# A change to a kernel

A Trainium2 kernel in raw Bass for eight cores. Each change is traced through the code before it is run; then its result is given, and at the end why.

## The inputs

The reference program's inputs, by name, type and shape, before any split over the cores:

~~~text
L0_attn_x: float32 [8, 2048, 1024]
L0_attn_Wq: float32 [1024, 1024]
L0_attn_Wk: float32 [1024, 1024]
L0_attn_Wv: float32 [1024, 1024]
L0_attn_Wo: float32 [1024, 1024]
L0_attn_gamma: float32 [1024]
L0_attn_beta: float32 [1024]
L0_attn_Wg1: float32 [1024, 64]
L0_attn_Wg2: float32 [64, 1024]
L0_ffn_W: float32 [1024, 1024]
L0_ffn_b: float32 [1024]
L0_ffn_lora_down: float32 [4, 100]
L0_ffn_lora_up: float32 [50, 4]
L0_ffn_down_aux: float32 [100, 1024]
L0_ffn_up_aux: float32 [1024, 50]
~~~

## The kernel

This version passes the check below. Parts that the changes do not touch are left out, as marked.

~~~python
import numpy as np
import ml_dtypes
import concourse.bass as bass
import concourse.mybir as mybir
from concourse.bass_utils import run_bass_kernel_spmd
F32 = mybir.dt.float32
BF16 = mybir.dt.bfloat16
I32 = mybir.dt.int32
AF = mybir.ActivationFunctionType
ALU = mybir.AluOpType
T = 2048
E = 1024
H = 16
DH = 64
CH = 128
NCH = T // CH
NPAIR = H // 2
NTILE = T // 128
TB = 256
NB = T // TB
EPS = 1e-5
NRING = 8
WQ, WK, WV, WF, WO = range(5)
BF = np.dtype(ml_dtypes.bfloat16)
def A(ten, row0, col0, dims, rowcount=None):
    stride = ten.shape[1]
    if rowcount is None:
        rowcount = ten.shape[0] - row0
    return bass.AP(ten, row0 * stride + col0, [[stride, rowcount]] + list(dims))
def _build_slopes(n):
    def po2(m):
        start = 2.0 ** (-(2.0 ** (-(np.log2(m) - 3))))
        return [start * start ** i for i in range(m)]
    if np.log2(n).is_integer():
        return po2(n)
    closest = 2 ** int(np.floor(np.log2(n)))
    return po2(closest) + _build_slopes(2 * closest)[0::2][: n - closest]
# ... lines 38 to 65 left out
        lamcb=lamcb.astype(BF), identb=np.eye(128, dtype=BF))
def block_steps(b, fill):
    g, h, t = 2 * b, 2 * b + 1, 2 * b + 4
    at = {i: [] for i in range(-1, 20)}
    after_o = max(fill.index(("O", b - 1, 3)), 7)
    after_f = fill.index(("F", b, 3))
    at[-1] += [("t1", b), ("s", g, 0)]
    at[0] += [("s", g, 1), ("kt", g)]
    if b == 1:
        at[1] += [("nt", 1)]
        at[3] += [("gd", b, 0)]
        at[4] += [("gd", b, 1)]
    else:
        at[1] += [("gd", b, 0)]
        at[3] += [("gd", b, 1)]
    at[2] += [("qkv", g), ("sv", g), ("kvm", g), ("ost", g), ("kvd", g + 1)]
    if b == 1:
        at[2] += [("y", 1)]
    at[4] += [("qh", h)]
    at[5] += [("no", g)]
    at[after_o] += [("nt", g), ("s", h, 0)]
    at[after_o + 1] += [("s", h, 1), ("kt", h), ("y", g)]
    at[after_o + 2] += [("qkv", h), ("sv", h), ("kvm", h), ("ost", h), ("kvd", h + 1)]
    if t < NTILE:
        at[5] += [("xst", t)]
        at[6] += [("xn", t), ("xst", t + 1)]
        at[8] += [("xn", t + 1)]
        at[max(after_f + 1, 9)] += [("xt", t)]
        at[max(after_f + 2, 12)] += [("xt", t + 1)]
    last = max(after_o + 5, 13)
    at[last] += [("no", h), ("qh", g + 2)]
    at[last + 1] += [("nt", h)]
    at[last + 3] += [("y", h)]
    s = list(at[-1])
    for i, u in enumerate(fill):
        s.append(u)
        s += at[i]
    return s
def four(kind, b):
    return [(kind, b, u) for u in range(4)]
def make_steps():
    s = [("xst", 0), ("xst", 1), ("xn", 0), ("xt", 0), ("xst", 2), ("xn", 1), ("xt", 1), ("xst", 3),
         ("xn", 2), ("xn", 3)]
    s += [("st", WQ, 0, 0), ("st", WQ, 1, 0), ("xt", 2), ("st", WQ, 2, 0), ("st", WQ, 3, 0),
          ("xt", 3), ("st", WQ, 4, 0), ("st", WQ, 0, 1), ("st", WQ, 1, 1), ("st", WQ, 5, 0),
          ("st", WQ, 2, 1), ("st", WQ, 3, 1), ("st", WQ, 6, 0), ("st", WQ, 4, 1), ("st", WQ, 5, 1),
          ("st", WQ, 7, 0), ("st", WQ, 6, 1), ("st", WQ, 7, 1)]
    for w, b in ((WK, 0), (WK, 1), (WV, 0)):
        s += [("st", w, k, b) for k in range(8)]
    s += [("small",), ("lp", 0), ("lp", 1), ("t1", 0), ("qh", 0), ("kvd", 0), ("s", 0, 0),
          ("V", 1, 0), ("lm", 0), ("lm", 1), ("s", 0, 1), ("kt", 0), ("V", 1, 1), ("gd", 0, 0),
          ("qkv", 0), ("sv", 0), ("kvm", 0), ("ost", 0), ("kvd", 1), ("qh", 1), ("wf", 0, 0),
          ("wf", 0, 1), ("V", 1, 2), ("gd", 0, 1), ("wf", 1, 0), ("wf", 1, 1), ("V", 1, 3),
          ("s", 1, 0), ("no", 0), ("wf", 2, 0), ("wf", 2, 1), ("wf", 3, 0), ("wf", 3, 1), ("s", 1, 1),
          ("kt", 1), ("wf", 4, 0), ("wf", 4, 1), ("nt", 0), ("qkv", 1), ("sv", 1), ("kvm", 1),
          ("ost", 1), ("kvd", 2), ("qh", 2), ("wf", 5, 0), ("wf", 5, 1), ("y", 0), ("wf", 6, 0),
          ("wf", 6, 1), ("wf", 7, 0), ("wf", 7, 1), ("xst", 4), ("no", 1), ("xn", 4), ("F", 0, 0),
          ("xst", 5), ("F", 0, 1), ("xn", 5), ("F", 0, 2), ("F", 0, 3), ("xt", 4), ("xt", 5)]
    s += [("cast", WO, k) for k in range(8)]
    s += block_steps(1, four("Q", 2) + four("K", 2) + four("O", 0) + four("F", 1) + four("V", 2))
    for b in range(2, NB - 1):
        s += block_steps(b, four("O", b - 1) + four("F", b) + four("Q", b + 1) + four("K", b + 1)
                         + four("V", b + 1))
    b = NB - 1
    g, h = 2 * b, 2 * b + 1
    s += [("t1", b), ("s", g, 0), ("O", b - 1, 0), ("s", g, 1), ("kt", g), ("qkv", g), ("gd", b, 0),
          ("O", b - 1, 1), ("gd", b, 1), ("sv", g), ("kvm", g), ("qh", h), ("ost", g), ("s", h, 0),
          ("O", b - 1, 2), ("s", h, 1), ("O", b - 1, 3), ("no", g), ("F", b, 0), ("qkv", h),
          ("sv", h), ("ost", h), ("nt", g), ("F", b, 1), ("F", b, 2), ("y", g), ("no", h),
          ("F", b, 3), ("nt", h), ("OL", 0, 0), ("OL", 0, 1), ("y", h), ("OL", 1, 0), ("OL", 1, 1)]
    return s
def build():
    nc = bass.Bass("TRN2", target_bir_lowering=False)
    dx = nc.dram_tensor("x", [T, E], F32, kind="ExternalInput").ap()
    dxt = nc.dram_tensor("xt", [NB * 128, 2048], F32, kind="ExternalInput").ap()
    dws = [nc.dram_tensor(n, [E, E], F32, kind="ExternalInput").ap()
           for n in ("wq", "wk", "wv", "wt", "wo")]
    dwg1 = nc.dram_tensor("wg1", [128, 512], F32, kind="ExternalInput").ap()
    dwg2 = nc.dram_tensor("wg2", [128, 512], F32, kind="ExternalInput").ap()
    dcol = nc.dram_tensor("cols", [128, 24], F32, kind="ExternalInput").ap()
    dldown = nc.dram_tensor("ldownt", [100, 4], F32, kind="ExternalInput").ap()
    dlup = nc.dram_tensor("lupt", [4, 50], F32, kind="ExternalInput").ap()
    ddaux = nc.dram_tensor("daux", [100, E], F32, kind="ExternalInput").ap()
    duaux = nc.dram_tensor("uauxt", [50, E], F32, kind="ExternalInput").ap()
    dmaskt = nc.dram_tensor("maskt", [128, H * CH], BF16, kind="ExternalInput").ap()
    dlamqb = nc.dram_tensor("lamqb", [128, 1024], BF16, kind="ExternalInput").ap()
    dlamkb = nc.dram_tensor("lamkb", [128, 1024], BF16, kind="ExternalInput").ap()
    dlamcb = nc.dram_tensor("lamcb", [128, 512], BF16, kind="ExternalInput").ap()
    didb = nc.dram_tensor("identb", [128, 128], BF16, kind="ExternalInput").ap()
    dy = nc.dram_tensor("y", [NB * 128, 2048], F32, kind="ExternalOutput").ap()
    cur = 16768
    off = {}
    def mk(name, shape, dt, at=None):
        nonlocal cur
        size = shape[1] * (2 if dt == BF16 else 4)
        if at is None:
            cur = (cur + 63) // 64 * 64
            at = cur
            cur += size
        off[name] = at
        return nc.alloc_sbuf_tensor_at(name, shape, dt, offset=at)
    WS = [mk(n, [128, 8192], BF16) for n in ("WQ", "WK", "WV", "WF", "WO")]
    WG1 = mk("WG1", [128, 1024], BF16)
    WG2 = mk("WG2", [128, 512], BF16)
    RING = [mk(f"RING{i}", [128, 1024], F32) for i in range(NRING)]
    XN = [mk(f"XN{i}", [128, 1024], BF16) for i in range(2)]
    XNT = [mk(f"XNT{i}", [128, 2048], BF16) for i in range(2)]
    QT = [mk(f"QT{i}", [128, 2048], BF16) for i in range(2)]
    KT = [mk(f"KT{i}", [128, 2048], BF16) for i in range(2)]
    VO = [mk(f"VO{i}", [128, 2048], BF16) for i in range(2)]
    G = mk("G", [128, 2048], BF16)
    TH = mk("TH", [128, 2048], F32)
    UN = mk("UN", [128, 1024], BF16)
    YT = mk("YT", [128, 2048], BF16)
    SAB = mk("SAB", [128, 2048], BF16)
    QH = [mk(f"QH{i}", [128, 1024], BF16) for i in range(2)]
    KTM = mk("KTM", [128, 1024], BF16)
    KVS = [mk(f"KVS{i}", [128, 512], BF16) for i in range(2)]
    KVD = mk("KVD", [128, 512], BF16)
    ON = mk("ON", [128, 1024], BF16)
    SG = [mk(f"SG{i}", [128, 512], F32) for i in range(2)]
    MASKT = mk("MASKT", [128, 2048], BF16)
    LAMQB = mk("LAMQB", [128, 1024], BF16)
    LAMKB = mk("LAMKB", [128, 1024], BF16)
    LAMCB = mk("LAMCB", [128, 512], BF16)
    IDB = mk("IDB", [128, 128], BF16)
    T1 = mk("T1", [128, 256], BF16)
    COLS = mk("COLS", [128, 24], F32)
    HALF = mk("HALF", [128, 16], F32)
    BSX = [mk(f"BSX{i}", [128, 12], F32) for i in range(2)]
    BSO = [mk(f"BSO{i}", [128, 12], F32) for i in range(2)]
    MVX = [mk(f"MVX{i}", [128, 2], F32) for i in range(2)]
    RSX = [mk(f"RSX{i}", [128, 1], F32) for i in range(2)]
    MVO = [mk(f"MVO{i}", [128, 2], F32) for i in range(2)]
    RSO = [mk(f"RSO{i}", [128, 2], F32) for i in range(2)]
    VEX = [mk(f"VEX{i}", [128, 1], F32) for i in range(2)]
    VEO = [mk(f"VEO{i}", [128, 1], F32) for i in range(2)]
    EXPO = mk("EXPO", [128, 1], F32)
    LUPB = mk("LUPB", [4, 50], BF16)
    LDB = mk("LDB", [100, 4], BF16)
    LUPL = mk("LUPL", [4, 50], F32)
    LDL = mk("LDL", [100, 4], F32)
# ... lines 208 to 210 left out
    DAUXL = mk("DAUXL", [100, 1024], F32, at=off["SG0"])
    UAUXL = mk("UAUXL", [50, 1024], F32, at=off["TH"] + 4096)
    DAUXB = mk("DAUXB", [100, 1024], BF16, at=off["YT"])
    LPB = mk("LPB", [4, 1024], BF16, at=off["YT"] + 2048)
    UAUXB = mk("UAUXB", [50, 1024], BF16, at=off["G"])
    LMB = mk("LMB", [50, 1024], BF16, at=off["G"] + 2048)
    PR = [nc.alloc_psum_tensor(f"pr{i}", [128, 512], F32) for i in range(4)]
    PS = nc.alloc_psum_tensor("ps", [128, 1024], F32)
    PO = nc.alloc_psum_tensor("po", [128, 1024], F32)
    BANK = [PR[0][:], PR[1][:], PS[:, 0:512], PS[:, 512:1024],
            PR[2][:], PR[3][:], PO[:, 0:512], PO[:, 512:1024]]
    def sem(name):
        return nc.alloc_semaphore(name)
# ... lines 224 to 226 left out
    s_id = sem("ident_loaded")
# ... lines 228 to 244 left out
    s_u = sem("unit_summed")
    s_ua = sem("unit_stored_act")
    s_ud = sem("unit_stored_dve")
# ... lines 248 to 259 left out
    s_un = sem("o_affine")
    s_y = sem("y_ready")
    s_res = sem("residual_added")
    STEPS = make_steps()
    LOADS = [("x", t) for t in range(4)]
    LOADS += [("w", w, k) for w in (WQ, WK, WV, WF) for k in range(8)]
    LOADS += [("x", 4), ("x", 5)]
    LOADS += [("w", WO, k) for k in range(8)]
    for b in range(NB):
# ... lines 269 to 271 left out
    RPOS = {e: n for n, e in enumerate(LOADS)}
    def loaded(e):
        return s_ring[RPOS[e] % NRING], 16 * (RPOS[e] // NRING + 1)
    def slot(e):
        return RING[RPOS[e] % NRING]
    TURNS = []
    for st in STEPS:
        if st[0] in ("Q", "K", "V", "F", "O", "OL", "lp", "lm", "wf", "t1", "xt", "kt", "nt", "kvm"):
            TURNS.append(st)
        elif st[0] == "gd":
            TURNS += [st + (0,), st + (1,)]
    TURN = {u: n for n, u in enumerate(TURNS)}
    OTHER = {"xt": s_xte, "kt": s_ktm, "nt": s_un, "kvm": s_kv}
    SUM, EMPTIED = {}, {}
    na, nd, nu = 20, 0, 20
    for u in TURNS:
        if u[0] in OTHER:
            EMPTIED[u] = (OTHER[u[0]], u[1] + 1)
            continue
        nu += 1
        SUM[u] = nu
        if u[0] in ("O", "OL", "wf"):
            nd += 1
            EMPTIED[u] = (s_ud, nd)
        else:
            na += 1
            EMPTIED[u] = (s_ua, na)
    def bank(u):
        return PR[TURN[u] % 4]
    def bank16(u):
        return PR[TURN[u] % 4][:].bitcast(BF16)
    def summed(u):
        return s_u, SUM[u]
    def bank_free(u):
        n = TURN[u]
        return EMPTIED[TURNS[n - 4]] if n >= 8 else (s_ua, (17, 18, 13, 14)[n % 4])
    def stored(kind, b, u):
        if (kind in "QK" and b < 2) or (kind, b) == ("V", 0):
            return s_ua, 8 * "QKV".index(kind) + 4 * b + u + 1
        return EMPTIED[(kind, b, u)]
    CASTS = [(w, k) for w in (WQ, WK, WV, WO) for k in range(8)]
    def cast_done(w, k):
        return s_cast, CASTS.index((w, k)) + 1
    def sp_program(sp):
        sp.dma_start(out=IDB[:], in_=didb).then_inc(s_id, 16)
        def store(b, h):
            sp.wait_ge(s_res, 4 * b + 2 * h + 2)
            n = RPOS[("r", b, h)]
            sp.dma_start(out=dy[b * 128:(b + 1) * 128, h * 1024:(h + 1) * 1024],
                         in_=RING[n % NRING][:]).then_inc(s_out[n % NRING], 16)
        nout = [0] * NRING
        for n, e in enumerate(LOADS):
            i = n % NRING
            if n >= NRING:
                old = LOADS[n - NRING]
                if old[0] == "x":
                    sp.wait_ge(s_xn, old[1] + 1)
                elif old[0] == "r":
                    store(old[1], old[2])
                    nout[i] += 1
                    sp.wait_ge(s_out[i], 16 * nout[i])
                elif old[1] == WF:
                    sp.wait_ge(*EMPTIED[("wf", old[2], 1)])
                else:
                    sp.wait_ge(*cast_done(old[1], old[2]))
            if e[0] == "x":
                src = dx[e[1] * 128:(e[1] + 1) * 128, :]
            elif e[0] == "r":
                src = dxt[e[1] * 128:(e[1] + 1) * 128, e[2] * 1024:(e[2] + 1) * 1024]
            else:
                src = dws[e[1]][e[2] * 128:(e[2] + 1) * 128, :]
            sp.dma_start(out=RING[i][:], in_=src).then_inc(s_ring[i], 16)
            if e == ("w", WV, 7):
                for dst, src in ((WG1L, dwg1), (WG2L, dwg2), (COLS, dcol), (DAUXL, ddaux),
                                 (UAUXL, duaux), (LUPL, dlup), (LDL, dldown)):
                    sp.dma_start(out=dst[:], in_=src).then_inc(s_c, 16)
                for dst, src in ((MASKT, dmaskt), (LAMQB, dlamqb), (LAMKB, dlamkb), (LAMCB, dlamcb)):
                    sp.dma_start(out=dst[:], in_=src).then_inc(s_m, 16)
        for e in LOADS[-NRING:]:
            if e[0] == "r" and e[1] < NB - 1:
                store(e[1], e[2])
                nout[RPOS[e] % NRING] += 1
        b = NB - 1
        for c in range(2):
            for u in range(2):
                n = RPOS[("r", b, u)]
                sp.wait_ge(s_res, 4 * b + 2 * c + u + 1)
                sp.dma_start(
                    out=bass.AP(dy.tensor, b * 128 * 2048 + u * 1024 + c * 128,
                                [[2048, 128], [256, 4], [1, 128]]),
                    in_=A(RING[n % NRING], 0, c * 128, [[256, 4], [1, 128]])).then_inc(s_last, 16)
        for i in range(NRING):
            if nout[i]:
                sp.wait_ge(s_out[i], 16 * nout[i])
        sp.wait_ge(s_last, 64)
    def dve_program(dve):
        nst = 0
        def mean_var(lo, hi, bst, mv):
            nonlocal nst
            dve.bn_stats(out=bst[:, 0:6], in_=lo)
            dve.bn_stats(out=bst[:, 6:12], in_=hi).then_inc(s_bst, 1)
            nst += 1
            dve.wait_ge(s_bst, nst)
            return dve.bn_aggr(out=mv[:], in_=bst[:])
        for st in STEPS:
# ... lines 377 to 429 left out
            elif kind == "kvm":
# ... lines 431 to 433 left out
                dve.tensor_tensor(out=KVS[(g + 1) % 2][:], in0=KVD[:], in1=bank(st)[:],
                                  op=ALU.add).then_inc(s_kv, 1)
            elif kind == "y":
                g = st[1]
                b, c = g // 2, g % 2
                dve.wait_ge(s_un, g + 1)
                dve.wait_ge(*EMPTIED[("gd", b, 1, 1)])
                if b >= 1 and c == 0:
                    dve.wait_ge(*summed(("O", b - 1, 3)))
                dve.scalar_tensor_tensor(
                    out=A(YT, 0, c * 128, [[256, 8], [1, 128]]),
                    in0=A(TH, 0, c * 128, [[256, 8], [1, 128]]), scalar=1.0,
                    in1=A(UN, 0, 0, [[128, 8], [1, 128]]),
                    op0=ALU.add, op1=ALU.mult).then_inc(s_y, 1)
            elif kind == "O":
                b, u = st[1], st[2]
                n = 4 * b + u
                dve.wait_ge(*summed(st))
                dve.wait_ge(*stored("F", b, u))
                if n >= 2:
                    dve.wait_ge(s_res, n - 1)
                dve.tensor_tensor(out=SG[n % 2][:], in0=bank(st)[:],
                                  in1=G[:, u * 512:(u + 1) * 512],
                                  op=ALU.mult).then_inc(s_ud, 1)
            elif kind == "OL":
                c, u = st[1], st[2]
                n = 4 * (NB - 1) + 2 * c + u
                dve.wait_ge(*summed(st))
                dve.wait_ge(*stored("F", NB - 1, 2 * u + 1))
                dve.wait_ge(s_res, n - 1)
                dve.tensor_tensor(out=SG[n % 2][:], in0=bank(st)[:],
                                  in1=A(G, 0, u * 1024 + c * 128, [[256, 4], [1, 128]]),
                                  op=ALU.mult).then_inc(s_ud, 1)
    def act_program(act):
        for st in STEPS:
            kind = st[0]
            if kind == "xt":
                t = st[1]
                act.wait_ge(s_xt, t + 1)
                act.activation(out=A(XNT[t // 2 % 2], 0, t % 2 * 128, [[256, 8], [1, 128]]),
                               in_=bank16(st), func=AF.Copy).then_inc(s_xte, 1)
            elif kind == "st" and st[2] == 7:
                w, b = st[1], st[3]
                for u in range(4):
                    act.wait_ge(s_u, 8 * w + 4 * b + u + 1)
                    act.activation(out=(QT, KT, VO)[w][b][:, u * 512:(u + 1) * 512],
                                   in_=BANK[4 * b + u], func=AF.Silu).then_inc(s_ua, 1)
            elif kind == "lp":
                act.wait_ge(*summed(st))
                act.activation(out=LPB[0:4, st[1] * 512:(st[1] + 1) * 512],
                               in_=bank(st)[0:4, :], func=AF.Copy).then_inc(s_ua, 1)
            elif kind == "lm":
                act.wait_ge(*summed(st))
                act.activation(out=LMB[0:50, st[1] * 512:(st[1] + 1) * 512],
                               in_=bank(st)[0:50, :], func=AF.Copy).then_inc(s_ua, 1)
            elif kind == "t1":
                act.wait_ge(*summed(st))
                act.activation(out=T1[:], in_=bank(st)[:, 0:256],
                               func=AF.Copy).then_inc(s_ua, 1)
            elif kind == "gd":
# ... lines 494 to 496 left out
                if b >= 1 and d == 0:
                    act.wait_ge(s_y, 2 * b)
                for r in range(2):
                    act.wait_ge(*summed(st + (r,)))
                    act.activation(out=A(TH, 0, (4 * d + r) * 256, [[512, 2], [1, 256]]),
                                   in_=A(bank(st + (r,)), 0, 0, [[256, 2], [1, 256]]),
                                   func=AF.Tanh, scale=0.5).then_inc(s_ua, 1)
            elif kind in ("Q", "K"):
                b, u = st[1], st[2]
                act.wait_ge(*summed(st))
                if kind == "Q" and u == 0:
                    act.wait_ge(s_qh, 2 * b - 2)
                dst = QT if kind == "Q" else KT
                act.activation(out=dst[b % 2][:, u * 512:(u + 1) * 512],
                               in_=bank(st)[:], func=AF.Silu).then_inc(s_ua, 1)
            elif kind == "V":
                b, u = st[1], st[2]
                act.wait_ge(*summed(st))
                act.activation(out=VO[b % 2][:, u * 512:(u + 1) * 512],
                               in_=bank(st)[:], func=AF.Silu).then_inc(s_ua, 1)
            elif kind == "F":
                b, u = st[1], st[2]
                act.wait_ge(*summed(st))
                if b >= 1:
                    act.wait_ge(*EMPTIED[("O", b - 1, u)])
                if b == 0 and u == 0:
                    act.wait_ge(s_c, 7 * 16)
                for i in range(2):
                    oc = 2 * u + i
                    ins = act.activation(out=G[:, oc * 256:(oc + 1) * 256],
                                         in_=bank(st)[:, i * 256:(i + 1) * 256],
                                         func=AF.Silu, bias=COLS[:, oc:oc + 1])
                ins.then_inc(s_ua, 1)
            elif kind == "no":
                g = st[1]
# ... lines 532 to 537 left out
            elif kind == "nt":
# ... lines 539 to 542 left out
                if g >= 1:
                    act.wait_ge(s_y, g)
                for f in range(8):
                    ins = act.activation(out=UN[:, f * 128:(f + 1) * 128],
                                         in_=bank16(st)[:, f * 128:(f + 1) * 128],
                                         func=AF.Identity, bias=HALF[:, 8 + f:9 + f],
                                         scale=HALF[:, f:f + 1])
                ins.then_inc(s_un, 1)
    def pe_program(pe):
        def transposes(st, src):
            for f in range(8):
                mm = pe.matmul(bank16(st)[:, f * 128:(f + 1) * 128], src(f), IDB[:],
                               start=(f == 0), stop=(f == 7), is_transpose=True)
            return mm
        for st in STEPS:
# ... lines 558 to 578 left out
            elif kind == "st":
                w, k, b = st[1], st[2], st[3]
                pe.wait_ge(*cast_done(w, k))
                if k == 0 and w == WQ:
                    pe.wait_ge(s_xte, 2 * b + 2)
                for u in range(4):
                    if k == 0 and w != WQ:
                        pe.wait_ge(s_ua, 8 * (w - 1) + 4 * b + u + 1)
                    if w == WV:
                        c, n = u // 2, u % 2
                        mm = pe.matmul(BANK[4 * b + u],
                                       XNT[b][:, k * 256 + c * 128:k * 256 + (c + 1) * 128],
                                       WS[w][:, k * 1024 + n * 512:k * 1024 + (n + 1) * 512],
                                       start=(k == 0), stop=(k == 7))
                    else:
                        for j in range(2):
                            oc = 2 * u + j
                            mm = pe.matmul(BANK[4 * b + u][:, j * 256:(j + 1) * 256],
                                           WS[w][:, k * 1024 + oc * 128:k * 1024 + (oc + 1) * 128],
                                           XNT[b][:, k * 256:(k + 1) * 256],
                                           start=(k == 0 and j == 0), stop=(k == 7 and j == 1))
                    if k == 7:
                        mm.then_inc(s_u, 1)
            elif kind == "lp":
                h = st[1]
                pe.wait_ge(*bank_free(st))
                pe.wait_ge(s_sm, 7)
                pe.matmul(bank(st)[0:4, :], LDB[:], DAUXB[:, h * 512:(h + 1) * 512],
                          start=True, stop=True).then_inc(s_u, 1)
            elif kind == "lm":
                h = st[1]
# ... lines 610 to 645 left out
            elif kind in ("Q", "K", "F", "O"):
# ... lines 647 to 658 left out
                for j in range(2):
                    oc = 2 * u + j
                    for k in range(8):
                        mm = pe.matmul(bank(st)[:, j * 256:(j + 1) * 256],
                                       WS[w][:, k * 1024 + oc * 128:k * 1024 + (oc + 1) * 128],
                                       src[:, k * 256:(k + 1) * 256],
                                       start=(j == 0 and k == 0), stop=(j == 1 and k == 7))
                mm.then_inc(s_u, 1)
            elif kind == "V":
                b, u = st[1], st[2]
                c, n = u // 2, u % 2
                pe.wait_ge(*bank_free(st))
                for k in range(8):
                    mm = pe.matmul(bank(st)[:],
                                   XNT[b % 2][:, k * 256 + c * 128:k * 256 + (c + 1) * 128],
                                   WS[WV][:, k * 1024 + n * 512:k * 1024 + (n + 1) * 512],
                                   start=(k == 0), stop=(k == 7))
                mm.then_inc(s_u, 1)
            elif kind == "OL":
                c, u = st[1], st[2]
                pe.wait_ge(*bank_free(st))
                pe.wait_ge(s_y, 2 * (NB - 1) + c + 1)
                for j in range(4):
                    oc = 4 * u + j
                    for k in range(8):
                        mm = pe.matmul(bank(st)[:, j * 128:(j + 1) * 128],
                                       WS[WO][:, k * 1024 + oc * 128:k * 1024 + (oc + 1) * 128],
                                       YT[:, k * 256 + c * 128:k * 256 + (c + 1) * 128],
                                       start=(j == 0 and k == 0), stop=(j == 3 and k == 7))
                mm.then_inc(s_u, 1)
            elif kind == "s":
                g, w = st[1], st[2]
                b, c = g // 2, g % 2
                pe.wait_ge(*stored("Q", b, 2 * w + 1))
                pe.wait_ge(*stored("K", b, 2 * w + 1))
                if g == 0 and w == 0:
                    pe.wait_ge(s_ua, 20)
                else:
                    pe.wait_ge(s_mk, 2 * g + w)
                for i in range(4):
                    col = (4 * w + i) * 256 + c * 128
                    for r in range(2):
                        mm = pe.matmul(PS[:, r * 512 + i * 128:r * 512 + (i + 1) * 128],
                                       KT[b % 2][r * 64:(r + 1) * 64, col:col + 128],
                                       QT[b % 2][r * 64:(r + 1) * 64, col:col + 128],
                                       start=(i == 0), stop=(i == 3), tile_position=(64 * r, 0))
                mm.then_inc(s_s, 1)
            elif kind == "qkv":
                g = st[1]
                pe.wait_ge(s_qh, g + 1)
                if g == 0:
                    pe.wait_ge(s_kv0, 1)
                    pe.wait_ge(s_ua, 16)
                else:
                    pe.wait_ge(s_kv, g)
                    pe.wait_ge(s_no, g)
# ... lines 715 to 747 left out
    def pool_program(pool):
        def cast(w, k):
            pool.wait_ge(*loaded(("w", w, k)))
            pool.tensor_copy(out=WS[w][:, k * 1024:(k + 1) * 1024],
                             in_=slot(("w", w, k))[:]).then_inc(s_cast, 1)
# ... lines 753 to 755 left out
        for st in STEPS:
# ... lines 757 to 815 left out
            elif kind == "O":
                b, u = st[1], st[2]
                n = 4 * b + u
                e = ("r", b, u // 2)
                pool.wait_ge(*EMPTIED[st])
                pool.wait_ge(*loaded(e))
                acc = slot(e)[:, (u % 2) * 512:(u % 2 + 1) * 512]
                pool.tensor_tensor(out=acc, in0=acc, in1=SG[n % 2][:],
                                   op=ALU.add).then_inc(s_res, 1)
            elif kind == "OL":
                c, u = st[1], st[2]
                n = 4 * (NB - 1) + 2 * c + u
                e = ("r", NB - 1, u)
                pool.wait_ge(*EMPTIED[st])
                pool.wait_ge(*loaded(e))
                acc = A(slot(e), 0, c * 128, [[256, 4], [1, 128]])
                pool.tensor_tensor(out=acc, in0=acc, in1=A(SG[n % 2], 0, 0, [[128, 4], [1, 128]]),
                                   op=ALU.add).then_inc(s_res, 1)
    with nc.Block() as block:
        block.sync(sp_program)
# ... lines 836 to 840 left out
_NC_CACHE = {}
# ... lines 842 to 850 left out
    def cont(a):
        return np.ascontiguousarray(a, dtype=f32)
# ... lines 853 to 870 left out
    xt = np.ascontiguousarray(
        xs.reshape(8, NB, TB, 8, 128).transpose(0, 1, 4, 3, 2).reshape(8, NB * 128, 2048))
# ... lines 873 to 878 left out
~~~

## The check

Each version is built for the chip and then run in the instruction-level simulator with its race detector on. The run must end, and the outputs must be finite and agree with the reference within bounds. A version can fail by a data race, a semaphore race, a deadlock, NaN or inf, wrong values, a read of memory that it has not written, or a refusal by the build. The simulator fills memory that was never written with NaN and refuses most reads of bytes that still belong to an earlier tile.

## Change 1, to the kernel above

~~~diff
--- before.py
+++ after.py
@@ -66,9 +66,10 @@
         lamcb=lamcb.astype(BF), identb=np.eye(128, dtype=BF))
 def block_steps(b, fill):
     g, h, t = 2 * b, 2 * b + 1, 2 * b + 4
-    at = {i: [] for i in range(-1, 20)}
+    n = len(fill)
+    at = {i: [] for i in range(-1, n)}
     after_o = max(fill.index(("O", b - 1, 3)), 7)
-    after_f = fill.index(("F", b, 3))
+    after_f = fill.index(("F", b, 3)) if ("F", b, 3) in fill else 0
     at[-1] += [("t1", b), ("s", g, 0)]
     at[0] += [("s", g, 1), ("kt", g)]
     if b == 1:
@@ -81,21 +82,21 @@
     at[2] += [("qkv", g), ("sv", g), ("kvm", g), ("ost", g), ("kvd", g + 1)]
     if b == 1:
         at[2] += [("y", 1)]
-    at[4] += [("qh", h)]
     at[5] += [("no", g)]
+    if t < NTILE:
+        at[3] += [("xst", t)]
+        at[5] += [("xn", t), ("xst", t + 1)]
+        at[6] += [("xn", t + 1)]
     at[after_o] += [("nt", g), ("s", h, 0)]
     at[after_o + 1] += [("s", h, 1), ("kt", h), ("y", g)]
     at[after_o + 2] += [("qkv", h), ("sv", h), ("kvm", h), ("ost", h), ("kvd", h + 1)]
     if t < NTILE:
-        at[5] += [("xst", t)]
-        at[6] += [("xn", t), ("xst", t + 1)]
-        at[8] += [("xn", t + 1)]
         at[max(after_f + 1, 9)] += [("xt", t)]
         at[max(after_f + 2, 12)] += [("xt", t + 1)]
-    last = max(after_o + 5, 13)
+    last = min(max(after_o + 5, 13), n - 3)
     at[last] += [("no", h), ("qh", g + 2)]
-    at[last + 1] += [("nt", h)]
-    at[last + 3] += [("y", h)]
+    at[last + 1] += [("nt", h), ("qh", h + 2)]
+    at[min(last + 3, n - 1)] += [("y", h)]
     s = list(at[-1])
     for i, u in enumerate(fill):
         s.append(u)
@@ -104,35 +105,40 @@
 def four(kind, b):
     return [(kind, b, u) for u in range(4)]
 def make_steps():
-    s = [("xst", 0), ("xst", 1), ("xn", 0), ("xt", 0), ("xst", 2), ("xn", 1), ("xt", 1), ("xst", 3),
-         ("xn", 2), ("xn", 3)]
-    s += [("st", WQ, 0, 0), ("st", WQ, 1, 0), ("xt", 2), ("st", WQ, 2, 0), ("st", WQ, 3, 0),
-          ("xt", 3), ("st", WQ, 4, 0), ("st", WQ, 0, 1), ("st", WQ, 1, 1), ("st", WQ, 5, 0),
-          ("st", WQ, 2, 1), ("st", WQ, 3, 1), ("st", WQ, 6, 0), ("st", WQ, 4, 1), ("st", WQ, 5, 1),
-          ("st", WQ, 7, 0), ("st", WQ, 6, 1), ("st", WQ, 7, 1)]
-    for w, b in ((WK, 0), (WK, 1), (WV, 0)):
-        s += [("st", w, k, b) for k in range(8)]
-    s += [("small",), ("lp", 0), ("lp", 1), ("t1", 0), ("qh", 0), ("kvd", 0), ("s", 0, 0),
-          ("V", 1, 0), ("lm", 0), ("lm", 1), ("s", 0, 1), ("kt", 0), ("V", 1, 1), ("gd", 0, 0),
-          ("qkv", 0), ("sv", 0), ("kvm", 0), ("ost", 0), ("kvd", 1), ("qh", 1), ("wf", 0, 0),
-          ("wf", 0, 1), ("V", 1, 2), ("gd", 0, 1), ("wf", 1, 0), ("wf", 1, 1), ("V", 1, 3),
-          ("s", 1, 0), ("no", 0), ("wf", 2, 0), ("wf", 2, 1), ("wf", 3, 0), ("wf", 3, 1), ("s", 1, 1),
-          ("kt", 1), ("wf", 4, 0), ("wf", 4, 1), ("nt", 0), ("qkv", 1), ("sv", 1), ("kvm", 1),
-          ("ost", 1), ("kvd", 2), ("qh", 2), ("wf", 5, 0), ("wf", 5, 1), ("y", 0), ("wf", 6, 0),
-          ("wf", 6, 1), ("wf", 7, 0), ("wf", 7, 1), ("xst", 4), ("no", 1), ("xn", 4), ("F", 0, 0),
-          ("xst", 5), ("F", 0, 1), ("xn", 5), ("F", 0, 2), ("F", 0, 3), ("xt", 4), ("xt", 5)]
+    s = [("xst", 0), ("xst", 1), ("xn", 0), ("xt", 0), ("xn", 1), ("xt", 1)]
+    s += [("st", WQ, 0, 0), ("st", WQ, 1, 0), ("xst", 2), ("xn", 2), ("xt", 2), ("st", WQ, 2, 0),
+          ("xst", 3), ("st", WQ, 3, 0), ("xn", 3), ("xt", 3), ("st", WQ, 4, 0), ("st", WQ, 0, 1),
+          ("st", WQ, 1, 1), ("st", WQ, 5, 0), ("st", WQ, 2, 1), ("st", WQ, 3, 1), ("st", WQ, 6, 0),
+          ("st", WQ, 4, 1), ("st", WQ, 5, 1), ("st", WQ, 7, 0), ("st", WQ, 6, 1), ("st", WQ, 7, 1)]
+    s += [("st", WK, k, 0) for k in range(8)]
+    s += [("small",), ("K", 1, 0), ("lp", 0), ("lp", 1), ("K", 1, 1), ("lm", 0), ("lm", 1),
+          ("wf", 0, 0), ("wf", 0, 1), ("K", 1, 2), ("wf", 1, 0), ("wf", 1, 1), ("wf", 2, 0),
+          ("wf", 2, 1), ("K", 1, 3), ("t1", 0)]
+    for k in range(3, 8):
+        s += [("wf", k, 0), ("wf", k, 1)]
+    s += [("cast", WV, k) for k in range(8)]
+    s += four("F", 0) + [("qh", 0), ("kvd", 0), ("qh", 1)] + four("V", 0)
+    s += [("s", 0, 0), ("V", 1, 0), ("s", 0, 1), ("kt", 0), ("V", 1, 1), ("gd", 0, 0), ("qkv", 0),
+          ("sv", 0), ("kvm", 0), ("ost", 0), ("kvd", 1), ("V", 1, 2), ("gd", 0, 1), ("s", 1, 0),
+          ("V", 1, 3), ("s", 1, 1), ("kt", 1), ("F", 1, 0), ("no", 0), ("xst", 4), ("F", 1, 1),
+          ("nt", 0), ("qkv", 1), ("sv", 1), ("kvm", 1), ("ost", 1), ("kvd", 2), ("qh", 2), ("F", 1, 2),
+          ("xn", 4), ("xst", 5), ("xt", 4), ("y", 0), ("xn", 5), ("F", 1, 3), ("xt", 5), ("no", 1),
+          ("qh", 3)]
     s += [("cast", WO, k) for k in range(8)]
-    s += block_steps(1, four("Q", 2) + four("K", 2) + four("O", 0) + four("F", 1) + four("V", 2))
-    for b in range(2, NB - 1):
+    s += block_steps(1, four("Q", 2) + four("K", 2) + four("O", 0) + four("V", 2))
+    for b in range(2, NB - 2):
         s += block_steps(b, four("O", b - 1) + four("F", b) + four("Q", b + 1) + four("K", b + 1)
                          + four("V", b + 1))
+    b = NB - 2
+    s += block_steps(b, four("O", b - 1) + four("Q", b + 1) + four("K", b + 1) + four("V", b + 1))
     b = NB - 1
     g, h = 2 * b, 2 * b + 1
-    s += [("t1", b), ("s", g, 0), ("O", b - 1, 0), ("s", g, 1), ("kt", g), ("qkv", g), ("gd", b, 0),
-          ("O", b - 1, 1), ("gd", b, 1), ("sv", g), ("kvm", g), ("qh", h), ("ost", g), ("s", h, 0),
-          ("O", b - 1, 2), ("s", h, 1), ("O", b - 1, 3), ("no", g), ("F", b, 0), ("qkv", h),
-          ("sv", h), ("ost", h), ("nt", g), ("F", b, 1), ("F", b, 2), ("y", g), ("no", h),
-          ("F", b, 3), ("nt", h), ("OL", 0, 0), ("OL", 0, 1), ("y", h), ("OL", 1, 0), ("OL", 1, 1)]
+    s += [("t1", b), ("s", g, 0), ("F", b - 1, 0), ("s", g, 1), ("kt", g), ("F", b - 1, 1),
+          ("gd", b, 0), ("qkv", g), ("sv", g), ("kvm", g), ("ost", g), ("F", b - 1, 2), ("gd", b, 1),
+          ("s", h, 0), ("F", b - 1, 3), ("s", h, 1), ("O", b - 1, 0), ("no", g), ("O", b - 1, 1),
+          ("qkv", h), ("sv", h), ("ost", h), ("O", b - 1, 2), ("nt", g), ("O", b - 1, 3), ("F", b, 0),
+          ("y", g), ("no", h), ("F", b, 1), ("F", b, 2), ("nt", h), ("F", b, 3), ("OL", 0, 0),
+          ("OL", 0, 1), ("y", h), ("OL", 1, 0), ("OL", 1, 1)]
     return s
 def build():
     nc = bass.Bass("TRN2", target_bir_lowering=False)
@@ -173,7 +179,7 @@
     QT = [mk(f"QT{i}", [128, 2048], BF16) for i in range(2)]
     KT = [mk(f"KT{i}", [128, 2048], BF16) for i in range(2)]
     VO = [mk(f"VO{i}", [128, 2048], BF16) for i in range(2)]
-    G = mk("G", [128, 2048], BF16)
+    G = [mk(f"G{i}", [128, 2048], BF16) for i in range(2)]
     TH = mk("TH", [128, 2048], F32)
     UN = mk("UN", [128, 1024], BF16)
     YT = mk("YT", [128, 2048], BF16)
@@ -189,6 +195,7 @@
     LAMKB = mk("LAMKB", [128, 1024], BF16)
     LAMCB = mk("LAMCB", [128, 512], BF16)
     IDB = mk("IDB", [128, 128], BF16)
+    WARM = mk("WARM", [128, 1], BF16)
     T1 = mk("T1", [128, 256], BF16)
     COLS = mk("COLS", [128, 24], F32)
     HALF = mk("HALF", [128, 16], F32)
@@ -212,8 +219,8 @@
     UAUXL = mk("UAUXL", [50, 1024], F32, at=off["TH"] + 4096)
     DAUXB = mk("DAUXB", [100, 1024], BF16, at=off["YT"])
     LPB = mk("LPB", [4, 1024], BF16, at=off["YT"] + 2048)
-    UAUXB = mk("UAUXB", [50, 1024], BF16, at=off["G"])
-    LMB = mk("LMB", [50, 1024], BF16, at=off["G"] + 2048)
+    UAUXB = mk("UAUXB", [50, 1024], BF16, at=off["G0"])
+    LMB = mk("LMB", [50, 1024], BF16, at=off["G0"] + 2048)
     PR = [nc.alloc_psum_tensor(f"pr{i}", [128, 512], F32) for i in range(4)]
     PS = nc.alloc_psum_tensor("ps", [128, 1024], F32)
     PO = nc.alloc_psum_tensor("po", [128, 1024], F32)
@@ -260,9 +267,11 @@
     s_un = sem("o_affine")
     s_y = sem("y_ready")
     s_res = sem("residual_added")
+    s_fin = sem("last_residual_added")
     STEPS = make_steps()
-    LOADS = [("x", t) for t in range(4)]
-    LOADS += [("w", w, k) for w in (WQ, WK, WV, WF) for k in range(8)]
+    LOADS = [("x", 0), ("x", 1), ("w", WQ, 0), ("w", WQ, 1), ("x", 2), ("w", WQ, 2), ("x", 3)]
+    LOADS += [("w", WQ, k) for k in range(3, 8)]
+    LOADS += [("w", w, k) for w in (WK, WF, WV) for k in range(8)]
     LOADS += [("x", 4), ("x", 5)]
     LOADS += [("w", WO, k) for k in range(8)]
     for b in range(NB):
@@ -282,20 +291,25 @@
             TURNS += [st + (0,), st + (1,)]
     TURN = {u: n for n, u in enumerate(TURNS)}
     OTHER = {"xt": s_xte, "kt": s_ktm, "nt": s_un, "kvm": s_kv}
+    STREAM = {}
+    for st in STEPS:
+        if st[0] == "st" and st[2] == 7:
+            STREAM[st] = [("st", "QK"[st[1]], st[3], u) for u in range(4)]
     SUM, EMPTIED = {}, {}
-    na, nd, nu = 20, 0, 20
-    for u in TURNS:
-        if u[0] in OTHER:
-            EMPTIED[u] = (OTHER[u[0]], u[1] + 1)
-            continue
-        nu += 1
-        SUM[u] = nu
-        if u[0] in ("O", "OL", "wf"):
-            nd += 1
-            EMPTIED[u] = (s_ud, nd)
-        else:
-            na += 1
-            EMPTIED[u] = (s_ua, na)
+    na, nd, nu = 0, 0, 0
+    for st in STEPS:
+        for u in STREAM.get(st, [st + (0,), st + (1,)] if st[0] == "gd" else [st]):
+            if u[0] in OTHER:
+                EMPTIED[u] = (OTHER[u[0]], u[1] + 1 + (u == ("nt", NCH - 1)))
+            elif u in TURN or st in STREAM:
+                nu += 1
+                SUM[u] = nu
+                if u[0] in ("O", "OL", "wf"):
+                    nd += 1
+                    EMPTIED[u] = (s_ud, nd)
+                else:
+                    na += 1
+                    EMPTIED[u] = (s_ua, na)
     def bank(u):
         return PR[TURN[u] % 4]
     def bank16(u):
@@ -304,12 +318,14 @@
         return s_u, SUM[u]
     def bank_free(u):
         n = TURN[u]
-        return EMPTIED[TURNS[n - 4]] if n >= 8 else (s_ua, (17, 18, 13, 14)[n % 4])
+        if n >= 8:
+            return EMPTIED[TURNS[n - 4]]
+        return EMPTIED[("st", "Q", n % 4 // 2, n % 2)]
     def stored(kind, b, u):
-        if (kind in "QK" and b < 2) or (kind, b) == ("V", 0):
-            return s_ua, 8 * "QKV".index(kind) + 4 * b + u + 1
-        return EMPTIED[(kind, b, u)]
+        return EMPTIED.get((kind, b, u)) or EMPTIED[("st", kind, b, u)]
     CASTS = [(w, k) for w in (WQ, WK, WV, WO) for k in range(8)]
+    def stream_bank(w, b, u):
+        return BANK[(2, 3, 6, 7)[u] if w == WK else 4 * b + u]
     def cast_done(w, k):
         return s_cast, CASTS.index((w, k)) + 1
     def sp_program(sp):
@@ -341,10 +357,11 @@
             else:
                 src = dws[e[1]][e[2] * 128:(e[2] + 1) * 128, :]
             sp.dma_start(out=RING[i][:], in_=src).then_inc(s_ring[i], 16)
-            if e == ("w", WV, 7):
+            if e == ("w", WK, 7):
                 for dst, src in ((WG1L, dwg1), (WG2L, dwg2), (COLS, dcol), (DAUXL, ddaux),
                                  (UAUXL, duaux), (LUPL, dlup), (LDL, dldown)):
                     sp.dma_start(out=dst[:], in_=src).then_inc(s_c, 16)
+            if e == ("w", WV, 7):
                 for dst, src in ((MASKT, dmaskt), (LAMQB, dlamqb), (LAMKB, dlamkb), (LAMCB, dlamcb)):
                     sp.dma_start(out=dst[:], in_=src).then_inc(s_m, 16)
         for e in LOADS[-NRING:]:
@@ -355,7 +372,10 @@
         for c in range(2):
             for u in range(2):
                 n = RPOS[("r", b, u)]
-                sp.wait_ge(s_res, 4 * b + 2 * c + u + 1)
+                if c == 0:
+                    sp.wait_ge(s_res, 4 * b + u + 1)
+                else:
+                    sp.wait_ge(s_fin, u + 1)
                 sp.dma_start(
                     out=bass.AP(dy.tensor, b * 128 * 2048 + u * 1024 + c * 128,
                                 [[2048, 128], [256, 4], [1, 128]]),
@@ -440,11 +460,15 @@
                 dve.wait_ge(*EMPTIED[("gd", b, 1, 1)])
                 if b >= 1 and c == 0:
                     dve.wait_ge(*summed(("O", b - 1, 3)))
-                dve.scalar_tensor_tensor(
-                    out=A(YT, 0, c * 128, [[256, 8], [1, 128]]),
-                    in0=A(TH, 0, c * 128, [[256, 8], [1, 128]]), scalar=1.0,
-                    in1=A(UN, 0, 0, [[128, 8], [1, 128]]),
-                    op0=ALU.add, op1=ALU.mult).then_inc(s_y, 1)
+                for i in range(2 if g == NCH - 1 else 1):
+                    n = 4 if g == NCH - 1 else 8
+                    if i == 1:
+                        dve.wait_ge(s_un, g + 2)
+                    dve.scalar_tensor_tensor(
+                        out=A(YT, 0, i * 1024 + c * 128, [[256, n], [1, 128]]),
+                        in0=A(TH, 0, i * 1024 + c * 128, [[256, n], [1, 128]]), scalar=1.0,
+                        in1=A(UN, 0, i * 512, [[128, n], [1, 128]]),
+                        op0=ALU.add, op1=ALU.mult).then_inc(s_y, 1)
             elif kind == "O":
                 b, u = st[1], st[2]
                 n = 4 * b + u
@@ -453,18 +477,29 @@
                 if n >= 2:
                     dve.wait_ge(s_res, n - 1)
                 dve.tensor_tensor(out=SG[n % 2][:], in0=bank(st)[:],
-                                  in1=G[:, u * 512:(u + 1) * 512],
+                                  in1=G[b % 2][:, u * 512:(u + 1) * 512],
                                   op=ALU.mult).then_inc(s_ud, 1)
             elif kind == "OL":
                 c, u = st[1], st[2]
                 n = 4 * (NB - 1) + 2 * c + u
                 dve.wait_ge(*summed(st))
                 dve.wait_ge(*stored("F", NB - 1, 2 * u + 1))
-                dve.wait_ge(s_res, n - 1)
+                dve.wait_ge(s_res, n - 1 - c * u)
+                if c * u:
+                    dve.wait_ge(s_fin, 1)
                 dve.tensor_tensor(out=SG[n % 2][:], in0=bank(st)[:],
-                                  in1=A(G, 0, u * 1024 + c * 128, [[256, 4], [1, 128]]),
+                                  in1=A(G[(NB - 1) % 2], 0, u * 1024 + c * 128, [[256, 4], [1, 128]]),
                                   op=ALU.mult).then_inc(s_ud, 1)
+                if c == 1:
+                    dve.wait_ge(*EMPTIED[st])
+                    dve.wait_ge(*loaded(("r", NB - 1, u)))
+                    acc = A(slot(("r", NB - 1, u)), 0, c * 128, [[256, 4], [1, 128]])
+                    dve.tensor_tensor(out=acc, in0=acc,
+                                      in1=A(SG[n % 2], 0, 0, [[128, 4], [1, 128]]),
+                                      op=ALU.add).then_inc(s_fin, 1)
     def act_program(act):
+        act.wait_ge(s_id, 16)
+        act.activation(out=WARM[:], in_=IDB[:, 0:1], func=AF.Silu)
         for st in STEPS:
             kind = st[0]
             if kind == "xt":
@@ -475,9 +510,9 @@
             elif kind == "st" and st[2] == 7:
                 w, b = st[1], st[3]
                 for u in range(4):
-                    act.wait_ge(s_u, 8 * w + 4 * b + u + 1)
-                    act.activation(out=(QT, KT, VO)[w][b][:, u * 512:(u + 1) * 512],
-                                   in_=BANK[4 * b + u], func=AF.Silu).then_inc(s_ua, 1)
+                    act.wait_ge(*summed(("st", "QK"[w], b, u)))
+                    act.activation(out=(QT, KT)[w][b][:, u * 512:(u + 1) * 512],
+                                   in_=stream_bank(w, b, u), func=AF.Silu).then_inc(s_ua, 1)
             elif kind == "lp":
                 act.wait_ge(*summed(st))
                 act.activation(out=LPB[0:4, st[1] * 512:(st[1] + 1) * 512],
@@ -504,7 +539,7 @@
             elif kind in ("Q", "K"):
                 b, u = st[1], st[2]
                 act.wait_ge(*summed(st))
-                if kind == "Q" and u == 0:
+                if kind == "Q" and u == 0 and b >= 2:
                     act.wait_ge(s_qh, 2 * b - 2)
                 dst = QT if kind == "Q" else KT
                 act.activation(out=dst[b % 2][:, u * 512:(u + 1) * 512],
@@ -517,13 +552,13 @@
             elif kind == "F":
                 b, u = st[1], st[2]
                 act.wait_ge(*summed(st))
-                if b >= 1:
-                    act.wait_ge(*EMPTIED[("O", b - 1, u)])
+                if b >= 2:
+                    act.wait_ge(*EMPTIED[("O", b - 2, u)])
                 if b == 0 and u == 0:
                     act.wait_ge(s_c, 7 * 16)
                 for i in range(2):
                     oc = 2 * u + i
-                    ins = act.activation(out=G[:, oc * 256:(oc + 1) * 256],
+                    ins = act.activation(out=G[b % 2][:, oc * 256:(oc + 1) * 256],
                                          in_=bank(st)[:, i * 256:(i + 1) * 256],
                                          func=AF.Silu, bias=COLS[:, oc:oc + 1])
                 ins.then_inc(s_ua, 1)
@@ -547,6 +582,8 @@
                                          in_=bank16(st)[:, f * 128:(f + 1) * 128],
                                          func=AF.Identity, bias=HALF[:, 8 + f:9 + f],
                                          scale=HALF[:, f:f + 1])
+                    if g == NCH - 1 and f == 3:
+                        ins.then_inc(s_un, 1)
                 ins.then_inc(s_un, 1)
     def pe_program(pe):
         def transposes(st, src):
@@ -582,21 +619,14 @@
                 if k == 0 and w == WQ:
                     pe.wait_ge(s_xte, 2 * b + 2)
                 for u in range(4):
-                    if k == 0 and w != WQ:
-                        pe.wait_ge(s_ua, 8 * (w - 1) + 4 * b + u + 1)
-                    if w == WV:
-                        c, n = u // 2, u % 2
-                        mm = pe.matmul(BANK[4 * b + u],
-                                       XNT[b][:, k * 256 + c * 128:k * 256 + (c + 1) * 128],
-                                       WS[w][:, k * 1024 + n * 512:k * 1024 + (n + 1) * 512],
-                                       start=(k == 0), stop=(k == 7))
-                    else:
-                        for j in range(2):
-                            oc = 2 * u + j
-                            mm = pe.matmul(BANK[4 * b + u][:, j * 256:(j + 1) * 256],
-                                           WS[w][:, k * 1024 + oc * 128:k * 1024 + (oc + 1) * 128],
-                                           XNT[b][:, k * 256:(k + 1) * 256],
-                                           start=(k == 0 and j == 0), stop=(k == 7 and j == 1))
+                    if k == 0 and w == WK:
+                        pe.wait_ge(*EMPTIED[("st", "Q", u // 2, 2 + u % 2)])
+                    for j in range(2):
+                        oc = 2 * u + j
+                        mm = pe.matmul(stream_bank(w, b, u)[:, j * 256:(j + 1) * 256],
+                                       WS[w][:, k * 1024 + oc * 128:k * 1024 + (oc + 1) * 128],
+                                       XNT[b][:, k * 256:(k + 1) * 256],
+                                       start=(k == 0 and j == 0), stop=(k == 7 and j == 1))
                     if k == 7:
                         mm.then_inc(s_u, 1)
             elif kind == "lp":
@@ -668,6 +698,8 @@
                 b, u = st[1], st[2]
                 c, n = u // 2, u % 2
                 pe.wait_ge(*bank_free(st))
+                if b == 0 and u == 0:
+                    pe.wait_ge(*cast_done(WV, 7))
                 for k in range(8):
                     mm = pe.matmul(bank(st)[:],
                                    XNT[b % 2][:, k * 256 + c * 128:k * 256 + (c + 1) * 128],
@@ -677,10 +709,11 @@
             elif kind == "OL":
                 c, u = st[1], st[2]
                 pe.wait_ge(*bank_free(st))
-                pe.wait_ge(s_y, 2 * (NB - 1) + c + 1)
-                for j in range(4):
-                    oc = 4 * u + j
-                    for k in range(8):
+                for k in range(8):
+                    if k % 4 == 0:
+                        pe.wait_ge(s_y, 2 * (NB - 1) + c + 1 + c * (k // 4))
+                    for j in range(4):
+                        oc = 4 * u + j
                         mm = pe.matmul(bank(st)[:, j * 128:(j + 1) * 128],
                                        WS[WO][:, k * 1024 + oc * 128:k * 1024 + (oc + 1) * 128],
                                        YT[:, k * 256 + c * 128:k * 256 + (c + 1) * 128],
@@ -692,7 +725,7 @@
                 pe.wait_ge(*stored("Q", b, 2 * w + 1))
                 pe.wait_ge(*stored("K", b, 2 * w + 1))
                 if g == 0 and w == 0:
-                    pe.wait_ge(s_ua, 20)
+                    pe.wait_ge(*EMPTIED[("st", "K", 0, 1)])
                 else:
                     pe.wait_ge(s_mk, 2 * g + w)
                 for i in range(4):
@@ -708,7 +741,7 @@
                 pe.wait_ge(s_qh, g + 1)
                 if g == 0:
                     pe.wait_ge(s_kv0, 1)
-                    pe.wait_ge(s_ua, 16)
+                    pe.wait_ge(*EMPTIED[("st", "K", 0, 3)])
                 else:
                     pe.wait_ge(s_kv, g)
                     pe.wait_ge(s_no, g)
@@ -822,7 +855,7 @@
                 acc = slot(e)[:, (u % 2) * 512:(u % 2 + 1) * 512]
                 pool.tensor_tensor(out=acc, in0=acc, in1=SG[n % 2][:],
                                    op=ALU.add).then_inc(s_res, 1)
-            elif kind == "OL":
+            elif kind == "OL" and st[1] == 0:
                 c, u = st[1], st[2]
                 n = 4 * (NB - 1) + 2 * c + u
                 e = ("r", NB - 1, u)
~~~

### Trace

1. Hunks in order.
- `block_steps`: `at` sized by `n`, `after_f` guarded, `xst`/`xn` earlier, `qh` moved to `last`/`last + 1`, `last` clamped.
- `make_steps`: new prefix. WK block 1 and WV block 0 leave the streamed form, F lags by a block at the end.
- `G` becomes two buffers, `WARM` is added, and `UAUXB`/`LMB` sit in `G0`.
- `s_fin` is added and `LOADS` is reordered.
- `SUM`/`EMPTIED`, `bank_free`, `stored` and `stream_bank` are recounted.
- SP: constants move after WK 7, and the last stores wait on `s_fin`.
- DVE: `y` 15 is split, O/OL use `G[b % 2]`, and OL with c = 1 adds its own residual.
- ACT: warm-up, stream, Q/F waits, and a double increment in `nt` 15.
- PE: stream banks, the V cast wait, and the OL loop exchange.
- Pool: OL only for c = 0.

2. Counts. ACT stores the streams at `("st", WQ, 7, 0)`, `("st", WQ, 7, 1)` and `("st", WK, 7, 0)`, giving `s_ua` 1..12. PE raises `s_u` 1..12 in the same order, and K(1,0) is 13 in both. `SUM` and `EMPTIED` follow STEPS order, as both engines do, so the counts agree.

3. Stream banks. K stream u = 0..3 uses BANK 2, 3, 6, 7 and waits on Q(0,2), Q(0,3), Q(1,2), Q(1,3), whose banks are `4 * b + u` = 2, 3, 6, 7. These match. Turns 4..7 are K(1,0), lp 0, lp 1, K(1,1) in PR0..PR3. They wait on Q(0,0), Q(0,1), Q(1,0), Q(1,1), which are BANK 0, 1, 4, 5 = PR0..PR3. The first `s` takes PS after K(0,1) and the first `qkv` takes PO after K(0,3). ACT drains in order, so both halves of each pair are out.

4. Ring. Indices: x0, x1, q0, q1, x2, q2, x3, q3 are 0..7, q4..q7 are 8..11, WK 12..19, WF 20..27, WV 28..35, x4, x5 at 36, 37, WO 38..45. WV k waits `EMPTIED[("wf", k, 1)]`, and all `wf` steps precede the WV casts. WO 6 and 7 wait for `xn` 4 and 5, which stand before the WO casts. No cycle appears in the printed order. Lines 269 to 271 hide the later order.

5. XNT and QT. `xt` 4 and 5 rewrite XNT[0] after the F, V and t1 reads of block 0 in PE order. In block 1, `xt` 6 is at index 9 and rewrites XNT[1] after t1 1 at -1; F(1) and V(1) stand in the prefix. In block 5, F(5) ends at index 7 and `xt` 14 is at 9. F(6), delayed to block 7, reads XNT[0], which nothing rewrites because t = 16 fails `t < NTILE`. Q(b+1) waits `s_qh` 2b, reached by `qh` 2b-1 of the previous block.

6. Block indices. Block 1 has 16 fills, `after_o` = 11 and `last` = min(16, 13) = 13. At 13, `qkv` h precedes `qh` g+2. At 14 stands `qh` h+2, and at 15 `y` h. All exist in `at`.

7. G. F(b) writes G[b % 2] after `EMPTIED[("O", b - 2, u)]`. F(6) waits O(4) and F(7) waits O(5). O(6) reads G[0] and OL reads G[1]. LMB and UAUXB in G0 are read by the `wf` matmuls, which PE completes before F(0) because, as the Trainium skill's TensorE page states, matmuls complete in program order; ACT waits F's sum. This closes.

8. Split of `y` 15. ACT raises `s_un` to 16 at f = 3 and 17 at f = 7. DVE waits 16, then 17, and raises `s_y` to 16, then 17. OL c = 1 waits 16 at k = 0 and 17 at k = 4, and k < 4 reads YT columns below 1024, which is the first half. OL c = 0 waits 15 both times. `EMPTIED[("nt", 15)]` is 17.

9. OL loop exchange. With k outside j, the start flag falls on k = 0, j = 0 only and clears the bank's bits. Columns of j = 1..3 find the bits clear at k = 0 and overwrite, then all accumulate (the Trainium skill's PSUM page). Values stand.

10. Space. Names up to T1 add up to 206592 bytes, the small padded ones to 1856, and the base is 16768: 225216 against 229376. 4160 bytes remain, with lines 208 to 210 unseen. WARM reads IDB after `s_id` 16, a legal ACT operand.

11. DVE tail. OL numbers are n = 28 (0,0), 29 (0,1), 30 (1,0), 31 (1,1), with SG[n % 2] = 0, 1, 0, 1. Pool raises `s_res` once per O (28 times), then for OL(0,0) to 29 and for OL(0,1) to 30. Pool's OL(0,1) reads SG[1] and only that instruction brings 30.
 The DVE wait is `dve.wait_ge(s_res, n - 1 - c * u)`: n = 29 waits 28, n = 30 waits 29, n = 31 waits 31 - 1 - 1 = 29.
 Is SG[1] free when n = 31 writes it? A value of 29 shows only that SG[0] of n = 28 was read.

12. Does another wait supply the missing 30? The added `dve.wait_ge(s_fin, 1)` is met by DVE's own add for (1,0), which reads SG[0]. That add waits `EMPTIED[st]`, a DVE count, and `loaded(("r", 7, 0))`, an SP count. `summed(("OL", 1, 1))` comes from PE, whose `bank_free` goes back to turns emptied by DVE and ACT, and whose `s_y` comes from DVE. `y` 15 waits `s_un`, raised by ACT for `nt` 15, whose step precedes OL(0,1); neither depends on Pool's add of OL(0,1). Only SP waits `s_res` 30, for a store after which DVE waits on nothing. Pool's OL(0,1) read of SG[1] and DVE's OL(1,1) write of SG[1] are therefore unordered.

13. The remaining tail. DVE's c = 1 adds touch columns 128..255 of each 256 in the ring slot, and Pool's c = 0 adds touch 0..127, so these are disjoint. SP stores c = 1 after `s_fin` 1 and 2, each raised by the matching add. DVE waits for its own product through `EMPTIED[st]` before the add.

14. Weighing. Counts, banks, the YT split and G all closed on printed lines; the one open place is SG[1] at n = 31, where the wait is one short of Pool's last read. The missing order holds on every schedule even if timing usually hides it, so the race detector is expected to report Pool's read against DVE's write. Hidden lines lie in other steps and could not order these two, since Pool's OL and DVE's OL are printed whole.

Verdict before the run: it fails with a data race (chance of passing: 5 in 100).

### Result

The version failed with a data race.

~~~text
RaceCondition: Single-core race (core 0)
WRITE(SG1_82) without proper synchronization with prior op READ(SG1_82) which is Pool instruction #186, but this WRITE is only synchronized with Pool instructions through #185.
Prior Instruction I-746 :  PL TensorTensor out=[dt.float32@RING7_57_set:[[1024, 128], [256, 4], [1, 128]]] in=[dt.float32@RING7_57_set:[[1024, 128], [256, 4], [1, 128]], dt.float32@SG1_82_set:[[512, 128], [1, 512]]] op=AluOpType.add  update:S[residual_added]++1
Current Instruction I-1447 : DVE TensorTensor out=[dt.float32@SG1_82_set:[[512, 128], [1, 512]]] in=[dt.float32@pr1_set:[[512, 128], [1, 512]], dt.bfloat16@G1_69_set+1152:[[2048, 128], [256, 4], [1, 128]]] op=AluOpType.mult  update:S[unit_stored_dve]++1
~~~

## Trying a fix

Steps 11 and 12 found it. Pool #186 is the `OL` (0,1) add into RING7, reading SG1 and raising `s_res` to 30; `G1+1152` marks DVE's (1,1) product. The term `- c * u` leaves DVE waiting for 29, Pool #185; the wait must be 30.

~~~diff
--- before.py
+++ after.py
@@ -485,5 +485,5 @@
                 dve.wait_ge(*summed(st))
                 dve.wait_ge(*stored("F", NB - 1, 2 * u + 1))
-                dve.wait_ge(s_res, n - 1 - c * u)
+                dve.wait_ge(s_res, n - 1)
                 if c * u:
                     dve.wait_ge(s_fin, 1)
~~~

The waits become 28, 29 and 30 for n = 29, 30 and 31, so SG1 is rewritten only after Pool's read. Pool reaches 28 + 2 = 30 and its `OL` (0,1) add needs only DVE's n = 29 product and a load, so no cycle forms. The other waits and the space total do not change. The race was reported at the last product, so little remains after it; an unprinted line could still hide a second fault. Chance of passing: 94 in 100.

The patched version passed the check.

The run confirms that waiting for 30 closes the reported race and that no other fault shows in the simulator; the patched version was not run on a chip. The patch cures the fault and gives up only the overlap of DVE's `OL` (1,1) product with Pool's `OL` (0,1) add, which was never safe. Every other part of the change stays; only the lowered count is taken back. The printed lines show no other place to mend.

## Why change 1 failed

The deciding rule: a slot may be rewritten only when the write is ordered after its last reader, here by a wait on the count which that reader raises. Before the change `n - 1` named that reader for each `OL` product, since Pool made all the residual adds. The Trainium skill's overview calls engines independent and unsynced access to the same memory a real hazard, so a chip could get a wrong residual sum for OL(0,1). Not run.

The trace in hindsight. The forecast was right, and by the real cause. Steps 11 and 12 decided it, and they hold: Pool's read was one count above DVE's wait, and no other wait supplied it.

The other recounts agree with the code: `s_un` 16 and 17, `s_y` 16 and 17, `last` = 13, and 225216 bytes with WARM among the small names.

Step 7 rests partly on left-out `wf` lines for who reads LMB and UAUXB, and step 10 on three unseen lines. The patched version's pass shows no fault in either in the simulator, nor in the ring order that step 4 left open.

To carry over. When part of a step's work moves to another engine and a wait count is lowered to fit, recount for each slot which increment its last reader on the old engine raises. A semaphore raised by the writer's own engine cannot stand in for that reader, unless the instruction that raised it was itself ordered after the read.
